# A change to a kernel

A Trainium2 kernel in raw Bass. Each change is traced through the code before it is run; then its result is given, and at the end why.

## The inputs

The reference program's inputs, by name, type and shape:

~~~text
x: float32 [6250, 256]
src: int32 [100000]
dst: int32 [100000]
edge_type_8: int32 [100000]
node_type_4: int32 [6250]
L0_gnn_k_linears: float32 [4, 256, 256]
L0_gnn_q_linears: float32 [4, 256, 256]
L0_gnn_v_linears: float32 [4, 256, 256]
L0_gnn_a_linears: float32 [4, 256, 256]
L0_gnn_relation_att: float32 [8, 4, 64, 64]
L0_gnn_relation_msg: float32 [8, 4, 64, 64]
L0_gnn_relation_pri: float32 [8, 4]
L0_gnn_skip: float32 [4]
L0_mix_Wq: float32 [256, 256]
L0_mix_Wk: float32 [256, 256]
L0_mix_Wv: float32 [256, 256]
L0_mix_Wm: float32 [256, 256]
L0_mix_W1: float32 [512, 512]
L0_mix_W2: float32 [512, 256]
L0_mix_g1: float32 [256]
L0_mix_b1: float32 [256]
L0_mix_g2: float32 [256]
L0_mix_b2: float32 [256]
L0_ffn_attention_mask: float32 [8, 1, 1, 512]
L0_ffn_wr: float32 [256, 1]
L0_ffn_br: float32 [1]
L0_ffn_w1: float32 [256, 1024]
L0_ffn_b1: float32 [1024]
L0_ffn_w2: float32 [1024, 256]
L0_ffn_b2: float32 [256]
~~~

## The kernel

This version passes the check below. Parts that the changes do not touch are left out, as marked.

~~~python
import numpy as np
import concourse.bass as bass
from concourse import mybir
f32, i32, i16, bf16 = mybir.dt.float32, mybir.dt.int32, mybir.dt.int16, mybir.dt.bfloat16
ALU = mybir.AluOpType
ACT = mybir.ActivationFunctionType
AX = mybir.AxisListType
P = 128
N, E, C = 6250, 100000, 256
NT = -(-N // P)
NP = NT * P
LAST = N - (NT - 1) * P
GT = 4
NG = -(-NT // GT)
CC = C // P
H, DK = 4, 64
R, T = 8, 4
GT2 = 2
TW = GT2 * P
CH = 256
HALF = CH // P
NCH = E // CH + (1 if E % CH else 0) + NT - 1
CG = -(-NCH // P)
NCP = CG * P
EP, EF = 125, 800
EPAD = E + CH
BIG = 1e30
LN_EPS, ATT_EPS = 1e-5, 1e-6
FF = 4 * C
FC = FF // P
KK = int(0.5 * N) - 1
AW = C + H
def tiles_of(g):
    return list(range(g * GT, min(NT, (g + 1) * GT)))
class Engine:
    def __init__(self, nc, eng, name):
        self.e, self.sem, self.count, self.seen = eng, nc.alloc_semaphore("done_" + name), 0, {}
    def need(self, *tokens):
        for tok in tokens:
            if tok is None:
                continue
            sem, value = tok
            if self.seen.get(id(sem), 0) < value:
                self.e.wait_ge(sem, value)
                self.seen[id(sem)] = value
    def mark(self, ins):
        self.count += 1
        ins.then_inc(self.sem, 1)
        return (self.sem, self.count)
class Slot:
    def __init__(self, nc, name):
        self.sem, self.value, self.last = nc.alloc_semaphore("dma_" + name), 0, None
    def start(self, eng, ins_of, *tokens):
        eng.need(self.last, *tokens)
        self.value += 16
        ins_of().then_inc(self.sem, 16)
        self.last = (self.sem, self.value)
        return self.last
class Banks:
    def __init__(self, banks):
        self.banks, self.free, self.at = banks, [None] * len(banks), -1
    def take(self, pe):
        self.at = (self.at + 1) % len(self.banks)
        pe.need(self.free[self.at])
        return self.at, self.banks[self.at]
def sort_edges(nc, d_dst, d_row, d_sorted, d_place, d_total, room, iota_row, iota_p, pool, unsorted, *ready):
    G = nc.gpsimd
    BLOCKS = -(-E // P)
    NODES = NP + P
    NF = NODES // P
    work, dma = nc.alloc_semaphore("sort_work"), nc.alloc_semaphore("sort_dma")
    lo = 0
    def part(*shape, dt=None):
        nonlocal lo
        n = int(np.prod(shape))
        ap = room[:, lo:lo + n]
        lo += n
        ap = ap if dt is None else ap.bitcast(dt)
        return ap if len(shape) == 1 else ap.rearrange("p (a b) -> p a b", a=shape[0])
    before, same = part(P), part(2, P)
    other, places, places2 = part(P), part(NF), part(NF)
    d_col, r_col, node, place, moved, target = (part(1) for _ in range(6))
    node_i, target_i = part(1, dt=i32), part(1, dt=i32)
    assert lo <= room.shape[1]
    def step(ins):
        ins.then_inc(work, 1)
        G.wait_ge(work, 1)
        G.sem_clear(work)
    def move(*dmas):
        for i, ins_of in enumerate(dmas):
            ins_of().then_inc(dma, 16)
            G.wait_ge(dma, 16 * (i + 1))
        G.dma_reset(range(dma.num, dma.num + 1))
        G.sem_clear(dma)
    def at_index(i):
        return bass.IndirectOffsetOnAxis(ap=i, axis=0)
# ... lines 97 to 134 left out
        step(G.tensor_tensor(out=moved, in0=moved, in1=a[:, NF - 1:NF], op=ALU.add))
        move(lambda: G.dma_start(d_total[:, :], moved),
             lambda: G.dma_start(other, d_total.rearrange("(o e) u -> o (e u)", o=1).to_broadcast([P, P])))
        step(G.tensor_tensor(out=other, in0=other, in1=before, op=ALU.mult))
# ... lines 139 to 148 left out
def build(nc, x, src, dst, etype, ntype, kW, qW, vW, aW, att, msg, pri, skip, mWq, mWk, mWv, mWm,
          mW1, mW2, g1, b1, g2, b2, wr, br, fw1, fb1, fw2, fb2, out):
    pe, act, dve = Engine(nc, nc.tensor, "pe"), Engine(nc, nc.scalar, "act"), Engine(nc, nc.vector, "dve")
    pool, sp = Engine(nc, nc.gpsimd, "pool"), Engine(nc, nc.sync, "sp")
    V, A, G, TE = nc.vector, nc.scalar, nc.gpsimd, nc.tensor
    d_dst = nc.dram_tensor("edge_dst", (EPAD, 1), f32)
    d_row = nc.dram_tensor("edge_row", (EPAD, 1), f32)
    d_sorted = [nc.dram_tensor("sorted_" + q, (EPAD, 1), f32) for q in ("dst", "row")]
    d_place = nc.dram_tensor("next_place", (NP + P, 1), f32)
    d_total = nc.dram_tensor("block_total", (P, 1), f32)
    d_rel = nc.dram_tensor("chunk_rel", (NCP, CH), bf16)
    d_off = nc.dram_tensor("chunk_off", (2, NCP), i16)
    d_base = nc.dram_tensor("base", (NP, C), f32)
    d_ktab = nc.dram_tensor("k_table", (NP * R, C), f32)
    d_vtab = nc.dram_tensor("v_table", (NP * R, C), f32)
    ARENA, E_SIZE = 53200, 5400
    arena = nc.alloc_sbuf_tensor("arena", [P, ARENA], f32)
    at = [0]
    def room(n):
        lo = at[0]
        at[0] += n
        assert at[0] <= ARENA, at[0]
        return lo
    def view(lo, n, pat=None, dt=None, **kw):
        ap = arena[:, lo:lo + n]
        if dt is not None:
            ap = ap.bitcast(dt)
        return ap.rearrange(pat, **kw) if pat else ap
    xT = view(room(CC * NP), CC * NP, "p (c n) -> p c n", c=CC)
    lo_big = room((NT + 1) * AW)
    q_all = view(lo_big, (NT + 1) * C)
    acc = view(lo_big, (NT + 1) * AW)
    lo_S = room(H * NCP * HALF)
# ... lines 182 to 185 left out
    ident, iota_row, ones = view(room(P), P), view(room(P), P), view(room(P), P)
    iota_p = view(room(1), 1)
# ... lines 188 to 193 left out
    lo_B = room(ARENA - at[0])
    B_SIZE = ARENA - lo_B
    banks = [nc.alloc_psum_tensor(f"bank{i}", [P, 512], f32) for i in range(8)]
    fg, bg = Banks(banks[0:3]), Banks(banks[3:6])
    allb = Banks(banks[0:6])
# ... lines 199 to 201 left out
    t_id = dve.mark(V.tensor_scalar(ident, iota_row, iota_p, None, ALU.is_equal))
    t_one = dve.mark(V.memset(ones, 1.0))
    def transpose(dst_ps, src_ap):
        return TE.transpose(dst_ps, src_ap, ident)
# ... lines 206 to 208 left out
        for _ in range(4):
# ... lines 210 to 218 left out
    sm = [small]
    def tiny(n, dt=None):
        lo = sm[0]
        sm[0] += n
        assert sm[0] <= small + 1000
        ap = arena[:, lo:lo + n]
        return ap if dt is None else ap.bitcast(dt)
# ... lines 226 to 234 left out
    def ln_stats(tile_aps, tok):
        n = len(tile_aps)
        dve.need(tok)
        ts = []
        for i, ap in enumerate(tile_aps):
            ts.append(dve.mark(V.bn_stats(stats[:, i, :], ap)))
        for i in range(n):
            dve.need(ts[i])
            t = dve.mark(V.bn_aggr(mv[:, i, :], stats[:, i, :]))
        dve.need(t)
        t = dve.mark(V.tensor_scalar(var[:, 0:n], mv[:, 0:n, 1], LN_EPS, None, ALU.add))
        return rsqrt(var[:, 0:n], rstd[:, 0:n], nt_tmp[:, 0:n], n, t)
    s_small = [Slot(nc, f"small{i}") for i in range(8)]
    nsm = [0]
    def load_small(dst_ap, src_ap, *tok):
        nsm[0] += 1
        return s_small[nsm[0] % 8].start(sp, lambda: nc.sync.dma_start(dst_ap, src_ap, allow_slow_non_contiguous=True), *tok)
    lo = lo_B
    Wt = view(lo, T * CC * C, "p (t c n) -> p t c n", t=T, c=CC); lo += T * CC * C
    BD = view(lo, CC * R * P, "p (c r n) -> p c r n", c=CC, r=R); lo += CC * R * P
    lo_M = lo
    M = view(lo, T * CC * TW, "p (t c n) -> p t c n", t=T, c=CC); lo += T * CC * TW
    zT = view(lo, CC * TW, "p (c n) -> p c n", c=CC); lo += CC * TW
    tabs = [view(lo + i * R * C, R * C, "p (r n) -> p r n", r=R) for i in range(2)]; lo += 2 * R * C
    ntr = [view(lo + i * TW, TW, dt=i32) for i in range(2)]; lo += 2 * TW
    assert lo <= lo_B + B_SIZE
    Wq = view(lo_S, T * CC * C, "p (t c n) -> p t c n", t=T, c=CC)
    lo = lo_E
    NX = 3
    xs = [view(lo + i * GT * C, GT * C, "p (t n) -> p t n", t=GT) for i in range(NX)]; lo += NX * GT * C
    xns = [view(lo + i * GT * C, GT * C, "p (t n) -> p t n", t=GT) for i in range(2)]; lo += 2 * GT * C
    b2row = view(lo, C); lo += C
    assert lo <= lo_E + E_SIZE
    sx = [Slot(nc, f"x{i}") for i in range(NX)]
    sbase = [Slot(nc, f"base{i}") for i in range(2)]
    t_zero = dve.mark(V.memset(xs[(NG - 1) % NX][:, :, :], 0.0))
    t_b2 = load_small(b2row, b2.rearrange("(o n) -> o n", o=1).to_broadcast([P, C]))
    x_free = [None] * NX
    x_free[(NG - 1) % NX] = t_zero
    def load_x(g):
        i = g % NX
        ts = tiles_of(g)
        if g < NG - 1:
            return sx[i].start(sp, lambda: nc.sync.dma_start(
                xs[i][:, 0:len(ts), :], x[g * 512:g * 512 + len(ts) * P, :].rearrange("(t p) n -> p t n", p=P)), x_free[i])
        return sx[i].start(sp, lambda: nc.sync.dma_start(xs[i][0:LAST, 0, :], x[g * 512:N, :]), x_free[i])
    tx = [None] * NG
    for g in range(NX):
        tx[g] = load_x(g) if not (g == (NG - 1) % NX) else sx[g].start(sp, lambda: nc.sync.dma_start(
            xs[g][:, :, :], x[g * 512:(g + 1) * 512, :].rearrange("(t p) n -> p t n", p=P)), t_zero)
    t_Wk = [load_small(Wt[:, t, :, :], kW[t].rearrange("(c p) n -> p c n", p=P)) for t in range(T)]
    t_Wq = [load_small(Wq[:, t, :, :], qW[t].rearrange("(c p) n -> p c n", p=P)) for t in range(T)]
    xn_free = [None, None]
    pe_read = [None, None]
    t_xT = [None] * NG
    for g in range(NG):
        ts = tiles_of(g)
        n = len(ts)
        xb, xnb = xs[g % NX], xns[g % 2]
        if g == NG - 1:
            dve.need(x_free[g % NX])
            tz = dve.mark(V.memset(xb[:, 0, :], 0.0))
            x_free[g % NX] = tz
            tx[g] = load_x(g)
        t = ln_stats([xb[:, i, :] for i in range(n)], tx[g])
        dve.need(t, xn_free[g % 2], pe_read[g % 2])
        for i in range(n):
            t = dve.mark(V.tensor_scalar(xnb[:, i, :], xb[:, i, :], mv[:, i, 0:1], rstd[:, i:i + 1], ALU.subtract, ALU.mult))
        pe.need(t, t_id)
        for c in range(CC):
            k, bank = allb.take(pe)
            for i in range(n):
                ins = transpose(bank[:, i * P:(i + 1) * P], xnb[:, i, c * P:(c + 1) * P])
            tp = pe.mark(ins)
            act.need(tp)
            t_xT[g] = allb.free[k] = act.mark(A.copy(xT[:, c, g * 512:g * 512 + n * P], bank[:, 0:n * P]))
        pe_read[g % 2] = tp
        pool.need(t, t_b2)
        tb = pool.mark(G.tensor_tensor(out=xb[:, 0:n, :], in0=xb[:, 0:n, :], in1=xnb[:, 0:n, :], op=ALU.add))
        xn_free[g % 2] = tb
        pool.need(tb)
        tb = pool.mark(G.tensor_tensor(out=xb[:, 0:n, :], in0=xb[:, 0:n, :],
                                       in1=b2row.unsqueeze(1).to_broadcast([P, n, C]), op=ALU.add))
        x_free[g % NX] = sbase[g % 2].start(sp, lambda: nc.sync.dma_start(
            d_base[g * 512:g * 512 + n * P, :].rearrange("(t p) n -> p t n", p=P), xb[:, 0:n, :]), tb)
        if g + NX < NG - 1:
            tx[g + NX] = load_x(g + NX)
    t_base_all = [s.last for s in sbase]
    E_free = [xn_free[0], xn_free[1], tp] + t_base_all
    def load_blocks(rel, *tok):
        dve.need(*tok)
        tz = dve.mark(V.memset(BD[:, :, :, :], 0.0))
        toks = []
        for c in range(CC):
            for h2 in range(2):
                toks.append(load_small(BD[h2 * DK:(h2 + 1) * DK, c, :, h2 * DK:(h2 + 1) * DK],
                                       rel[:, 2 * c + h2, :, :].rearrange("r d e -> d r e"), tz))
        return toks
    tb4 = load_blocks(att)
    for c in range(CC):
        for h2 in range(2):
            t_pri = load_small(priP[h2 * DK:(h2 + 1) * DK, c, :],
                               pri.rearrange("r (h o) -> h o r", o=1)[2 * c + h2].to_broadcast([DK, R]))
            tb4.append(t_pri)
    pe.need(*tb4)
    for c in range(CC):
        for r0 in range(0, R, 4):
            k, bank = allb.take(pe)
            for r in range(r0, r0 + 4):
                ins = transpose(bank[:, (r - r0) * P:(r - r0 + 1) * P], BD[:, c, r, :])
            tp = pe.mark(ins)
            dve.need(tp, *tb4)
            for r in range(r0, r0 + 4):
                t_att = dve.mark(V.tensor_scalar(BD[:, c, r, :], bank[:, (r - r0) * P:(r - r0 + 1) * P],
                                                 priP[:, c, r:r + 1], float(1.0 / np.sqrt(DK)), ALU.mult, ALU.mult))
            allb.free[k] = t_att
    s_nt = [Slot(nc, f"ntype{i}") for i in range(2)]
    s_tab = [Slot(nc, f"table{i}") for i in range(2)]
    tab_last = []
    def make_table(bk, table, t_w, with_q, t_free, evac, steps):
        nt_free, m_free, z_free, tab_free = [None, None], t_free, None, [None, None]
        k_tile = 0
        for g in range(-(-NT // GT2)):
            n = min(GT2, NT - g * GT2)
            w = n * P
            valid = min(N - g * TW, w)
            row = ntr[g % 2]
            tn = s_nt[g % 2].start(sp, lambda: nc.sync.dma_start(
                row[:, 0:valid], ntype[g * TW:g * TW + valid].rearrange("(o n) -> o n", o=1).to_broadcast([P, valid])), nt_free[g % 2])
            if valid < w:
                dve.need(nt_free[g % 2])
                tm = dve.mark(V.memset(row[:, valid:w], 0))
                dve.need(tm)
            dve.need(tn, t_xT[g * GT2 // GT], m_free)
            for t in range(T):
                tm = dve.mark(V.scalar_tensor_tensor(
                    out=M[:, t, :, 0:w], in0=row[:, 0:w].unsqueeze(1).to_broadcast([P, CC, w]), scalar=float(t),
                    in1=xT[:, :, g * TW:g * TW + w], op0=ALU.is_equal, op1=ALU.mult))
            nt_free[g % 2] = tm
            yield
            pe.need(tm, *t_w)
            for oc in range(CC):
                k, bank = bk.take(pe)
                for i in range(T * CC):
                    t, c = divmod(i, CC)
                    ins = TE.matmul(bank[:, 0:w], lhsT=Wt[:, t, c, oc * P:(oc + 1) * P], rhs=M[:, t, c, 0:w],
                                    start=i == 0, stop=i == T * CC - 1)
                    if i == 3 and steps:
                        yield
                tp = pe.mark(ins)
                act.need(tp, z_free)
                tz = bk.free[k] = act.mark(A.copy(zT[:, oc, 0:w], bank[:, 0:w]))
            if with_q:
                for i4 in range(n):
                    k, bank = bk.take(pe)
                    for i in range(T * CC):
                        t, c = divmod(i, CC)
                        ins = TE.matmul(bank[:, 0:C], lhsT=M[:, t, c, i4 * P:(i4 + 1) * P], rhs=Wq[:, t, c, :],
                                        start=i == 0, stop=i == T * CC - 1)
                    tp = pe.mark(ins)
                    act.need(tp)
                    t_q = bk.free[k] = act.mark(A.copy(q_all[:, (g * GT2 + i4) * C:(g * GT2 + i4 + 1) * C], bank[:, 0:C]))
            m_free = tp
            yield
            pe.need(tz)
            for i4 in range(n):
                tile = g * GT2 + i4
                tb = tabs[k_tile % 2]
                te = []
                for c in range(CC):
                    for half in range(2):
                        k, bank = bk.take(pe)
                        tp = pe.mark(TE.matmul(bank[:, :], lhsT=zT[:, c, i4 * P:(i4 + 1) * P],
                                               rhs=BD[:, c, half * 4:half * 4 + 4, :], start=True, stop=True))
                        o, i_ = tb[:, half * 4:half * 4 + 4, c * P:(c + 1) * P], bank[:, :].rearrange("p (r n) -> p r n", r=4)
                        if evac == "both" and half:
                            dve.need(tp, tab_free[k_tile % 2])
                            t_e = dve.mark(V.tensor_copy(o, i_))
                        else:
                            act.need(tp, tab_free[k_tile % 2])
                            t_e = act.mark(A.copy(o, i_))
                        bk.free[k] = t_e
                        te.append(t_e)
                    if steps:
                        yield
                tab_free[k_tile % 2] = s_tab[k_tile % 2].start(sp, lambda: nc.sync.dma_start(
                    table[tile * P * R:(tile + 1) * P * R, :].rearrange("(p r) n -> p (r n)", r=R),
                    tb.rearrange("p r n -> p (r n)")), *te)
                k_tile += 1
                yield
            z_free = tp
        tab_last[:] = [tab_free[0], tab_free[1], m_free, z_free, nt_free[0], nt_free[1], tm]
        if with_q:
            tab_last.append(t_q)
    lo = lo_E
    ed_i = view(lo, EF, dt=i32)[0:EP, :]; lo += EF
    ed = view(lo, EF)[0:EP, :]; lo += EF
    es_i = view(lo, EF, dt=i32)[0:EP, :]; lo += EF
    et_i = view(lo, EF, dt=i32)[0:EP, :]; lo += EF
    junk = view(lo, EF // 2, dt=bf16)[0:EP, :]; lo += EF // 2
    cnt = view(lo, NT + 1)[0:EP, :]; lo += NT + 1
    nxt_i, nxt = view(lo, 1, dt=i32)[0:EP, :], view(lo + 1, 1)[0:EP, :]; lo += 2
    lo_sort = lo
    t_d = load_small(ed_i, dst.rearrange("(p f) -> p f", p=EP), *E_free)
    t_s = load_small(es_i, src.rearrange("(p f) -> p f", p=EP), *E_free)
    t_t = load_small(et_i, etype.rearrange("(p f) -> p f", p=EP), *E_free)
    dve.need(*E_free)
    t = dve.mark(V.memset(nxt_i, 2 ** 24))
    t_n = load_small(nxt_i[0:EP - 1, :], dst.rearrange("(p f) -> p f", p=EP)[1:EP, 0:1], t)
# ... lines 444 to 456 left out
    t2 = dve.mark(V.memset(padv[:, 2:4], 0.0))
# ... lines 458 to 463 left out
    NB = NT
# ... lines 465 to 468 left out
    k, bank = allb.take(pe)
    tp = pe.mark(TE.matmul(bank[:, 0:NB + 1], lhsT=ones[0:EP, :], rhs=cnt, start=True, stop=True))
# ... lines 471 to 511 left out
    t_off = load_small(offr[0:1, :], d_off.rearrange("o (n u) -> u (o n)", u=1), t_c)
    lo = lo_E
# ... lines 514 to 533 left out
    t_rel = load_small(d_rel.rearrange("(g p) e -> p g e", p=P), rel_bf[:, :, :], t_rb)
# ... lines 535 to 540 left out
    NQ = 4
# ... lines 542 to 558 left out
    CR = [view(b_ + i * NCP, NCP)[0:H, :] for b_ in (lo_S + 3072, lo) for i in range(2)]
    lo += 2 * NCP
    assert lo <= lo_E + E_SIZE
    def to_rows(dst_row, src_pg, *tok):
        pe.need(*tok)
        k, bank = allb.take(pe)
        for g in range(CG):
            ins = transpose(bank[0:H, g * P:(g + 1) * P], src_pg(g))
        tp = pe.mark(ins)
        dve.need(tp)
        allb.free[k] = dve.mark(V.tensor_copy(dst_row, bank[0:H, :]))
        return allb.free[k]
# ... lines 571 to 587 left out
    for r_ in (brkA, brkB, eqp, eqn):
        t_cr = dve.mark(V.tensor_scalar(r_, r_, -1.0, BIG, ALU.add, ALU.mult))
    t_qz = dve.mark(V.memset(q_all[:, NT * C:(NT + 1) * C], 0.0))
    for _ in make_table(allb, d_ktab, t_Wk + t_Wq + [t_att], True, None, "both", False):
        pass
    k_done = list(tab_last)
    def background():
        tw_ = [load_small(Wt[:, t, :, :], vW[t].rearrange("(c p) n -> p c n", p=P), *k_done) for t in range(T)]
        tb_ = load_blocks(msg, *k_done)
        yield
        yield from make_table(bg, d_vtab, tw_ + tb_, False, None, "act", True)
        v_done.extend(tab_last)
        yield from mix()
    v_done = []
    mix_done = []
    def elu1(o, ps, tmp, tok, free):
        dve.need(tok, free)
        t = dve.mark(V.tensor_scalar(tmp, ps, 0.0, None, ALU.min))
        act.need(t)
        t = act.mark(A.activation(tmp, tmp, ACT.Exp))
        dve.need(t)
        return dve.mark(V.scalar_tensor_tensor(out=o, in0=ps, scalar=0.0, in1=tmp, op0=ALU.max, op1=ALU.add))
    def mix():
        lo = lo_B
        WKV = view(lo, CC * 2 * C, "p (c n) -> p c n", c=CC); lo += CC * 2 * C
        WQ = view(lo, CC * C, "p (c n) -> p c n", c=CC); lo += CC * C
        WM = view(lo, CC * C, "p (c n) -> p c n", c=CC); lo += CC * C
# ... lines 615 to 617 left out
        QT = view(lo, CC * 512, "p (c n) -> p c n", c=CC); lo += CC * 512
        KVB = view(lo, CC * P, "p (c n) -> p c n", c=CC); lo += CC * P
        KSB = view(lo, CC * P, "p (c n) -> p c n", c=CC); lo += CC * P
# ... lines 621 to 624 left out
        base = view(lo, GT * C, "p (t n) -> p t n", t=GT); lo += GT * C
# ... lines 626 to 629 left out
        VX = P + 1
        Vb = [view(lo_h + 4 * C + i * CC * VX, CC * VX, "p (c n) -> p c n", c=CC) for i in range(2)]
        tw_ = [load_small(WKV[:, :, 0:C], mWk.rearrange("(c p) n -> p c n", p=P), *v_done),
               load_small(WKV[:, :, C:2 * C], mWv.rearrange("(c p) n -> p c n", p=P), *v_done),
               load_small(WQ, mWq.rearrange("(c p) n -> p c n", p=P), *v_done),
               load_small(WM, mWm.rearrange("(c p) n -> p c n", p=P), *v_done),
               load_small(W1, mW1.rearrange("(c p) n -> p c n", p=P), *v_done),
               load_small(W2, mW2.rearrange("(c p) n -> p c n", p=P), *v_done),
# ... lines 638 to 644 left out
        HM = 32
# ... lines 646 to 767 left out
    lo = lo_E
    NR = 5
    ring = [view(lo + i * HALF * C, HALF * C, "p (j n) -> p j n", j=HALF) for i in range(NR)]; lo += NR * HALF * C
    lo_E2 = lo
    RB = 4
# ... lines 773 to 780 left out
    got = {}
    def gather(i, table):
        g, c = divmod(i, P)
        s = i % NR
        toks = []
        for j in range(HALF):
            toks.append(s_ring[s][j].start(pool, lambda: G.indirect_dma_start(
                ring[s][:, j, :], None, table[:, :], bass.IndirectOffsetOnAxis(ap=idxE[:, g, j, c:c + 1], axis=0)),
                t_edge, t_cr, ring_free[s], *tabtok))
        got[i] = toks
    work = background()
    spent = [0]
    def advance(n):
        for _ in range(n):
            next(work, None)
    tabtok[:] = k_done
    LOOK = NR - 1
    relB_free = [None, None]
    t_relB = [None, None]
    def load_relB(kb):
        s = kb % 2
        n = min(RB, NCH - kb * RB)
        t_relB[s] = s_relB[s].start(sp, lambda: nc.sync.dma_start(
            relB[s][:, 0:n, :], d_rel[kb * RB:kb * RB + n, :].rearrange("(o k) e -> o (k e)", o=1).to_broadcast([P, n * CH])),
            t_rel, t_edge, t_cr, relB_free[s])
# ... lines 806 to 811 left out
    reg_batch = {}
    def offsets(i, row, eng, limit):
        if i % 8 == 0:
            n = min(8, NCP - i)
            _, vals = nc.values_load_multi_w_load_instructions(
                offr[0:1, row * NCP + i:row * NCP + i + n], engines=[eng], min_val=0, max_val=limit,
                skip_runtime_bounds_check_because="a chunk's tile is at most the number of tiles")
            reg_batch[eng] = vals
        return reg_batch[eng][i % 8]
    def make_oh(i):
        s, b = i % 3, (i // RB) % 2
        dve.need(t_relB[b], oh_free[s])
        t_oh[i] = dve.mark(V.tensor_scalar(oh[s], relB[b][:, i % RB, :], iota_p, None, ALU.is_equal))
        if i % RB == RB - 1 or i == NCH - 1:
            relB_free[b] = t_oh[i]
            if (i // RB + 2) * RB < NCH:
                load_relB(i // RB + 2)
    make_oh(0)
    make_oh(1)
    pe.need(t_off, t_qz, *k_done)
    STEPS1 = 1
    t_sc = t_cr
    for i in range(NCH):
        g, c = divmod(i, P)
        if i + LOOK < NCH:
            gather(i + LOOK, d_ktab)
        k, bank = fg.take(pe)
        off = offsets(i, 0, mybir.EngineType.PE, NT * C)
        pe.need(t_oh[i])
        for j in range(HALF):
            ins = TE.matmul(bank[:, j * C:(j + 1) * C], lhsT=oh[i % 3][:, j * P:(j + 1) * P],
                            rhs=q_all[:, bass.ds(off, C)], start=True, stop=True)
        oh_free[i % 3] = tp = pe.mark(ins)
        if i + 2 < NCH:
# ... lines 846 to 859 left out
    tz = dve.mark(V.memset(S_all[:, :, CG - 1, :, lastc:P], 0.0))
    lo = lo_E2
    F = [view(lo + i * CH, CH) for i in range(4)]; lo += 4 * CH
    LM = view(lo, CG * H, "p (g h) -> p g h", g=CG); lo += CG * H
    FM = view(lo, CG * H, "p (g h) -> p g h", g=CG); lo += CG * H
# ... lines 865 to 876 left out
    n_ = 0
# ... lines 878 to 889 left out
    allb = Banks(banks[0:2])
    allb.free = list(fg.free[0:2])
    t1 = to_rows(rLM, lambda g: LM[:, g, :], t)
    t2 = to_rows(rFM, lambda g: FM[:, g, :], t)
# ... lines 894 to 903 left out
        k, bank = allb.take(pe)
        for g in range(CG):
            ins = TE.transpose(bank[:, g * H:(g + 1) * H], r_[:, g * P:(g + 1) * P], ident[0:H, 0:H])
        tp = pe.mark(ins)
# ... lines 908 to 911 left out
    n_ = 0
# ... lines 913 to 930 left out
    lo = lo_E2
# ... lines 932 to 940 left out
    def finish_chunk(i, k, bank, tp):
        nonlocal t_acc
        off = offsets(i, 1, mybir.EngineType.DVE, NT * AW)
        dve.need(tp, t_acc)
        t_acc = fg.free[k] = dve.mark(V.tensor_tensor(out=acc[:, bass.ds(off, AW)], in0=acc[:, bass.ds(off, AW)], in1=bank[:, 0:AW], op=ALU.add))
# ... lines 946 to 962 left out
        k, bank = fg.take(pe)
# ... lines 964 to 971 left out
    for _ in work:
        pass
    ALLB = Banks(banks)
    ALLB.free = [t_acc] * 8
    pe.need(t_acc, *mix_done)
    done = [t_acc, tp, t_a] + mix_done
    lo = lo_B
# ... lines 979 to 992 left out
    lo = lo_S
# ... lines 994 to 1010 left out
    for ty in range(1, T):
# ... lines 1012 to 1016 left out
    lo = lo_E
    ag = view(lo, GT * C, "p (t n) -> p t n", t=GT); lo += GT * C
    x1 = [view(lo + i * GT * C, GT * C, "p (t n) -> p t n", t=GT) for i in range(2)]; lo += 2 * GT * C
    MA = view(lo, CC * T * P, "p (t c n) -> p t c n", t=T, c=CC); lo += CC * T * P
# ... lines 1021 to 1027 left out
    x1_free, nt_free = list([t_acc] * 2), [t_acc] * 2
# ... lines 1029 to 1034 left out
        ts = tiles_of(g)
# ... lines 1036 to 1038 left out
        valid = min(N - g * 512, w)
        rows_d = d_base[g * 512:g * 512 + w, :].rearrange("(t p) n -> p t n", p=P)
        tb_ = s_b2[s].start(sp, lambda: nc.sync.dma_start(x1[s][:, 0:n, :], rows_d), x1_free[s], *done)
        tn = s_nt2[s].start(sp, lambda: nc.sync.dma_start(
            ntr2[s][:, 0:valid], ntype[g * 512:g * 512 + valid].rearrange("(o n) -> o n", o=1).to_broadcast([P, valid])), nt_free[s], *done)
# ... lines 1044 to 1051 left out
        for i4 in range(n):
# ... lines 1053 to 1056 left out
        for i4 in range(n):
# ... lines 1058 to 1078 left out
        nt_free[s] = tm
        t = ln_stats([x1[s][:, i, :] for i in range(n)], t)
        dve.need(t, ag_free)
        for i4 in range(n):
# ... lines 1083 to 1097 left out
        k, bank = ALLB.take(pe)
        for i4 in range(n):
# ... lines 1100 to 1102 left out
        tp = pe.mark(ins)
        dve.need(tp, *tf_)
        t_w = ALLB.free[k] = dve.mark(V.tensor_scalar(wS[:, ts[0]:ts[0] + n], bank[:, 0:n], brP, None, ALU.add))
# ... lines 1106 to 1118 left out
    lo = lo_S2
# ... lines 1120 to 1122 left out
    tri = view(lo, P); lo += P
# ... lines 1124 to 1131 left out
    def count(src, thr_ap, op, tok):
        dve.need(tok)
        t = dve.mark(V.tensor_scalar(cmpv, src, thr_ap, None, op, ALU.add, accum_out=cntp))
        pe.need(t)
        k, bank = ALLB.take(pe)
        tp = pe.mark(TE.matmul(bank[:, 0:1], lhsT=ones, rhs=cntp, start=True, stop=True))
        dve.need(tp)
        return k, bank
    def largest(src, tok):
        dve.need(tok)
        t = dve.mark(V.memset(thr, 0.0))
        for bit in range(15, -1, -1):
            dve.need(t)
            t = dve.mark(V.tensor_scalar(cand, thr, float(1 << bit), None, ALU.add))
            k, bank = count(src, cand, ALU.is_ge, t)
            t = ALLB.free[k] = dve.mark(V.tensor_scalar(keep, bank[:, 0:1], float(KK), float(1 << bit), ALU.is_ge, ALU.mult))
            dve.need(t)
            t = dve.mark(V.tensor_tensor(out=thr, in0=thr, in1=keep, op=ALU.add))
        return t
# ... lines 1151 to 1161 left out
    k, bank = count(klo, thr, ALU.is_gt, t)
# ... lines 1163 to 1166 left out
    t_tri = dve.mark(V.tensor_scalar(tri, iota_row, iota_p, None, ALU.is_gt))
    pe.need(t, t_tri)
    k, bank = ALLB.take(pe)
    TE.matmul(bank[:, 0:NT], lhsT=tri, rhs=eqm, start=True, stop=True)
    tp = pe.mark(TE.matmul(bank[:, 64:64 + NT], lhsT=ones, rhs=eqm, start=True, stop=True))
# ... lines 1172 to 1185 left out
    lo = lo_E
# ... lines 1187 to 1193 left out
        ts = tiles_of(g)
# ... lines 1195 to 1198 left out
        tb_ = s_b4[s].start(sp, lambda: nc.sync.dma_start(xb2[s][:, 0:n, :], rows_d), x2_free[s], *x1_all, ag_free, tp)
        for oc in range(FC):
# ... lines 1201 to 1207 left out
        for i4 in range(n):
# ... lines 1209 to 1223 left out
_INS = ["x", "src", "dst", "edge_type_8", "node_type_4", "L0_gnn_k_linears", "L0_gnn_q_linears", "L0_gnn_v_linears",
# ... lines 1225 to 1227 left out
def kernel(**inputs):
# ... lines 1229 to 1233 left out
    for name in _INS:
        a = _np.ascontiguousarray(inputs[name])
        arrays["in_" + name] = a
        args.append(nc.dram_tensor("in_" + name, a.shape, mybir.dt.from_np(a.dtype), kind="ExternalInput").ap())
    o = nc.dram_tensor("out_x", (N, C), f32, kind="ExternalOutput").ap()
# ... lines 1239 to 1242 left out
~~~

## The check

Each version is built for the chip and then run in the instruction-level simulator with its race detector on. The run must end, and the outputs must be finite and agree with the reference within bounds. A version can fail by a data race, a semaphore race, a deadlock, NaN or inf, wrong values, a read of memory that it has not written, or a refusal by the build. The simulator fills memory that was never written with NaN and refuses most reads of bytes that still belong to an earlier tile.

## Change 1, to the kernel above

~~~diff
--- before.py
+++ after.py
@@ -15,8 +15,8 @@
 CC = C // P
 H, DK = 4, 64
 R, T = 8, 4
-GT2 = 2
-TW = GT2 * P
+NTS = (N + T * (P - 1)) // P
+KQV = 3 * C
 CH = 256
 HALF = CH // P
 NCH = E // CH + (1 if E % CH else 0) + NT - 1
@@ -160,6 +160,9 @@
     d_off = nc.dram_tensor("chunk_off", (2, NCP), i16)
     d_base = nc.dram_tensor("base", (NP, C), f32)
     d_ktab = nc.dram_tensor("k_table", (NP * R, C), f32)
+    d_xn = nc.dram_tensor("xn", (NP, C), f32)
+    d_kqv = nc.dram_tensor("kqv", (NP, KQV), f32)
+    d_slot = nc.dram_tensor("node_of_slot", (NTS * P, 1), f32)
     d_vtab = nc.dram_tensor("v_table", (NP * R, C), f32)
     ARENA, E_SIZE = 53200, 5400
     arena = nc.alloc_sbuf_tensor("arena", [P, ARENA], f32)
@@ -250,15 +253,35 @@
         nsm[0] += 1
         return s_small[nsm[0] % 8].start(sp, lambda: nc.sync.dma_start(dst_ap, src_ap, allow_slow_non_contiguous=True), *tok)
     lo = lo_B
-    Wt = view(lo, T * CC * C, "p (t c n) -> p t c n", t=T, c=CC); lo += T * CC * C
+    W = [view(lo + c * T * KQV, T * KQV) for c in range(CC)]; lo += CC * T * KQV
     BD = view(lo, CC * R * P, "p (c r n) -> p c r n", c=CC, r=R); lo += CC * R * P
-    lo_M = lo
-    M = view(lo, T * CC * TW, "p (t c n) -> p t c n", t=T, c=CC); lo += T * CC * TW
-    zT = view(lo, CC * TW, "p (c n) -> p c n", c=CC); lo += CC * TW
+    NGX, NKQV = 4, 3
+    xg = [view(lo + i * C, C) for i in range(NGX)]; lo += NGX * C
+    xgT = [view(lo + i * C, C, "p (c n) -> p c n", c=CC) for i in range(2)]; lo += 2 * C
+    kqv = [view(lo + i * KQV, KQV) for i in range(NKQV)]; lo += NKQV * KQV
+    assert lo <= lo_B + B_SIZE
+    lo = lo_B
     tabs = [view(lo + i * R * C, R * C, "p (r n) -> p r n", r=R) for i in range(2)]; lo += 2 * R * C
-    ntr = [view(lo + i * TW, TW, dt=i32) for i in range(2)]; lo += 2 * TW
-    assert lo <= lo_B + B_SIZE
-    Wq = view(lo_S, T * CC * C, "p (t c n) -> p t c n", t=T, c=CC)
+    NZ = 3
+    zin = [view(lo + i * C, C) for i in range(NZ)]; lo += NZ * C
+    zT = [view(lo + i * C, C, "p (c n) -> p c n", c=CC) for i in range(2)]; lo += 2 * C
+    assert lo <= lo_B + CC * T * KQV
+    lo = lo_S
+    tri = view(lo, P); lo += P
+    ntN, ntN_i = view(lo, P)[0:NT, :], view(lo + P, P, dt=i32)[0:NT, :]; lo += 2 * P
+    ntP = view(lo, NT); lo += NT
+    is_t, before, colsum, colend = (view(lo + i * T * NT, T * NT, "p (t j) -> p t j", t=T) for i in range(4)); lo += 4 * T * NT
+    t_cnt, t_tiles, t_first, t_end = (view(lo + i * T, T) for i in range(4)); lo += 4 * T
+    t_ti = view(lo, T, dt=i32); lo += T
+    slot, slot_i = view(lo, NT), view(lo + NT, NT, dt=i32); lo += 2 * NT
+    node_f = view(lo, NT); lo += NT
+    padN = view(lo, P)[0:NTS, :]; lo += P
+    slotN = view(lo, P)[0:NTS, :]; lo += P
+    node_i = view(lo, NTS, dt=i32); lo += NTS
+    w_off, w_cmp = view(lo, NTS), view(lo + NTS, NTS); lo += 2 * NTS
+    w_off_i = view(lo, NTS // 2, dt=i16); lo += NTS // 2
+    zero22 = view(lo, KQV); lo += KQV
+    assert lo <= lo_S + 3072
     lo = lo_E
     NX = 3
     xs = [view(lo + i * GT * C, GT * C, "p (t n) -> p t n", t=GT) for i in range(NX)]; lo += NX * GT * C
@@ -268,6 +291,10 @@
     sx = [Slot(nc, f"x{i}") for i in range(NX)]
     sbase = [Slot(nc, f"base{i}") for i in range(2)]
     t_zero = dve.mark(V.memset(xs[(NG - 1) % NX][:, :, :], 0.0))
+    dve.need(t_zero)
+    t = dve.mark(V.memset(ntN_i, T))
+    t_n = [load_small(ntN_i[0:NT - 1, :], ntype[0:(NT - 1) * P].rearrange("(j p) -> j p", p=P), t),
+           load_small(ntN_i[NT - 1:NT, 0:LAST], ntype[(NT - 1) * P:N].rearrange("(o p) -> o p", o=1), t)]
     t_b2 = load_small(b2row, b2.rearrange("(o n) -> o n", o=1).to_broadcast([P, C]))
     x_free = [None] * NX
     x_free[(NG - 1) % NX] = t_zero
@@ -282,9 +309,74 @@
     for g in range(NX):
         tx[g] = load_x(g) if not (g == (NG - 1) % NX) else sx[g].start(sp, lambda: nc.sync.dma_start(
             xs[g][:, :, :], x[g * 512:(g + 1) * 512, :].rearrange("(t p) n -> p t n", p=P)), t_zero)
-    t_Wk = [load_small(Wt[:, t, :, :], kW[t].rearrange("(c p) n -> p c n", p=P)) for t in range(T)]
-    t_Wq = [load_small(Wq[:, t, :, :], qW[t].rearrange("(c p) n -> p c n", p=P)) for t in range(T)]
+    t_W = [load_small(W[c].rearrange("p (t m) -> p t m", t=T)[:, :, i * C:(i + 1) * C],
+                      w_[:, c * P:(c + 1) * P, :].rearrange("t p n -> p t n"))
+           for i, w_ in enumerate((kW, qW, vW)) for c in range(CC)]
+    t_pad = dve.mark(V.memset(padN, float(N)))
+    t_z22 = dve.mark(V.memset(zero22, 0.0))
+    t_pad = load_small(d_slot.rearrange("(j p) u -> j (p u)", p=P), padN, t_pad)
+    t_z22 = load_small(d_kqv[N:NP, :], zero22[0:NP - N, :], t_z22)
+    dve.need(*t_n)
+    t = dve.mark(V.tensor_copy(ntN, ntN_i))
+    t_tri = dve.mark(V.tensor_scalar(tri, iota_row, iota_p, None, ALU.is_gt))
+    pe.need(t, t_id, t_tri, t_one)
+    k, bank = allb.take(pe)
+    tp = pe.mark(TE.transpose(bank[:, 0:NT], ntN, ident[0:NT, 0:NT]))
+    dve.need(tp)
+    allb.free[k] = t = dve.mark(V.tensor_copy(ntP, bank[:, 0:NT]))
+    dve.need(t)
+    for ty in range(T):
+        t = dve.mark(V.tensor_scalar(is_t[:, ty, :], ntP, float(ty), None, ALU.is_equal))
+    pe.need(t)
+    k, bank = allb.take(pe)
+    TE.matmul(bank[:, 0:T * NT], lhsT=tri, rhs=is_t, start=True, stop=True)
+    k2, bank2 = allb.take(pe)
+    tp = pe.mark(TE.matmul(bank2[:, 0:T * NT], lhsT=ones, rhs=is_t, start=True, stop=True))
+    dve.need(tp)
+    t = dve.mark(V.tensor_copy(before, bank[:, 0:T * NT].rearrange("p (t j) -> p t j", t=T)))
+    t2 = allb.free[k] = allb.free[k2] = dve.mark(V.tensor_copy(colsum, bank2[:, 0:T * NT].rearrange("p (t j) -> p t j", t=T)))
+    dve.need(t2)
+    for ty in range(T):
+        t = dve.mark(V.tensor_tensor_scan(out=colend[:, ty, :], data0=colsum[:, ty, :], data1=colsum[:, ty, :], initial=0.0,
+                                          op0=ALU.add, op1=ALU.bypass))
+    dve.need(t)
+    t = dve.mark(V.tensor_scalar(t_ti, colend[:, :, NT - 1], float(P - 1), None, ALU.add))
+    dve.need(t)
+    t = dve.mark(V.tensor_scalar(t_ti, t_ti, int(np.log2(P)), None, ALU.arith_shift_right))
+    dve.need(t)
+    t = dve.mark(V.tensor_copy(t_tiles, t_ti))
+    dve.need(t)
+    t = dve.mark(V.tensor_tensor_scan(out=t_end, data0=t_tiles, data1=t_tiles, initial=0.0, op0=ALU.add, op1=ALU.bypass))
+    dve.need(t)
+    t = dve.mark(V.tensor_tensor(out=t_first, in0=t_end, in1=t_tiles, op=ALU.subtract))
+    t2 = dve.mark(V.tensor_tensor(out=colend, in0=colend, in1=colsum, op=ALU.subtract))
+    dve.need(t, t2)
+    t = dve.mark(V.tensor_scalar(t_first, t_first, float(P), None, ALU.mult))
+    t2 = dve.mark(V.tensor_tensor(out=colend, in0=colend, in1=before, op=ALU.add))
+    dve.need(t, t2)
+    t = dve.mark(V.tensor_tensor(out=colend, in0=colend, in1=t_first.unsqueeze(2).to_broadcast([P, T, NT]), op=ALU.add))
+    dve.need(t)
+    t = dve.mark(V.tensor_tensor(out=colend, in0=colend, in1=is_t, op=ALU.mult))
+    dve.need(t)
+    t = dve.mark(V.tensor_reduce(slot, colend.rearrange("p t j -> p j t"), AX.X, ALU.add))
+    dve.need(t)
+    t_slot = dve.mark(V.tensor_copy(slot_i, slot))
+    t_nf = pool.mark(G.iota(node_f, [[P, NT]], base=0, channel_multiplier=1, allow_small_or_imprecise_dtypes=True))
+    t = dve.mark(V.tensor_scalar(w_off, iota_row[:, 0:NTS], t_end[:, 0:1], None, ALU.is_ge))
+    for ty in range(1, T - 1):
+        t2 = dve.mark(V.tensor_scalar(w_cmp, iota_row[:, 0:NTS], t_end[:, ty:ty + 1], None, ALU.is_ge))
+        dve.need(t, t2)
+        t = dve.mark(V.tensor_tensor(out=w_off, in0=w_off, in1=w_cmp, op=ALU.add))
+        dve.need(t)
+    t_woff = dve.mark(V.tensor_scalar(w_off_i, w_off, float(KQV), None, ALU.mult))
+    s_slot = [Slot(nc, f"slot{i}") for i in range(4)]
+    def place_nodes(j):
+        rows = P if j < NT - 1 else LAST
+        s_slot[j % 4].start(pool, lambda: G.indirect_dma_start(
+            d_slot[:, :], bass.IndirectOffsetOnAxis(ap=slot_i[0:rows, j:j + 1], axis=0), node_f[0:rows, j:j + 1], None),
+            t_slot, t_nf, t_pad)
     xn_free = [None, None]
+    s_xn = [Slot(nc, f"xn{i}") for i in range(2)]
     pe_read = [None, None]
     t_xT = [None] * NG
     for g in range(NG):
@@ -297,7 +389,7 @@
             x_free[g % NX] = tz
             tx[g] = load_x(g)
         t = ln_stats([xb[:, i, :] for i in range(n)], tx[g])
-        dve.need(t, xn_free[g % 2], pe_read[g % 2])
+        dve.need(t, xn_free[g % 2], pe_read[g % 2], s_xn[g % 2].last)
         for i in range(n):
             t = dve.mark(V.tensor_scalar(xnb[:, i, :], xb[:, i, :], mv[:, i, 0:1], rstd[:, i:i + 1], ALU.subtract, ALU.mult))
         pe.need(t, t_id)
@@ -309,6 +401,10 @@
             act.need(tp)
             t_xT[g] = allb.free[k] = act.mark(A.copy(xT[:, c, g * 512:g * 512 + n * P], bank[:, 0:n * P]))
         pe_read[g % 2] = tp
+        s_xn[g % 2].start(sp, lambda: nc.sync.dma_start(
+            d_xn[g * 512:g * 512 + n * P, :].rearrange("(t p) n -> p t n", p=P), xnb[:, 0:n, :]), t)
+        for j in ts:
+            place_nodes(j)
         pool.need(t, t_b2)
         tb = pool.mark(G.tensor_tensor(out=xb[:, 0:n, :], in0=xb[:, 0:n, :], in1=xnb[:, 0:n, :], op=ALU.add))
         xn_free[g % 2] = tb
@@ -320,7 +416,8 @@
         if g + NX < NG - 1:
             tx[g + NX] = load_x(g + NX)
     t_base_all = [s.last for s in sbase]
-    E_free = [xn_free[0], xn_free[1], tp] + t_base_all
+    t_xn_all = [s.last for s in s_xn]
+    E_free = [xn_free[0], xn_free[1], tp] + t_base_all + t_xn_all
     def load_blocks(rel, *tok):
         dve.need(*tok)
         tz = dve.mark(V.memset(BD[:, :, :, :], 0.0))
@@ -348,84 +445,108 @@
                 t_att = dve.mark(V.tensor_scalar(BD[:, c, r, :], bank[:, (r - r0) * P:(r - r0 + 1) * P],
                                                  priP[:, c, r:r + 1], float(1.0 / np.sqrt(DK)), ALU.mult, ALU.mult))
             allb.free[k] = t_att
-    s_nt = [Slot(nc, f"ntype{i}") for i in range(2)]
+    t_sl = load_small(slotN, d_slot.rearrange("(j p) u -> j (p u)", p=P), *[q.last for q in s_slot])
+    pe.need(t_sl)
+    k, bank = allb.take(pe)
+    tp = pe.mark(TE.transpose(bank[:, 0:NTS], slotN, ident[0:NTS, 0:NTS]))
+    act.need(tp)
+    t_node = allb.free[k] = act.mark(A.copy(node_i, bank[:, 0:NTS]))
+    s_xg = [Slot(nc, f"xg{i}") for i in range(NGX)]
+    s_kqv = [Slot(nc, f"kqv{i}") for i in range(NKQV)]
+    xg_free, xgT_free = [None] * NGX, [None] * 2
+    t_xgT, t_kqv = {}, {}
+    def at_nodes(s):
+        return bass.IndirectOffsetOnAxis(ap=node_i[:, s:s + 1], axis=0)
+    def gather_x(s):
+        s_xg[s % NGX].start(pool, lambda: G.indirect_dma_start(xg[s % NGX], None, d_xn[:, :], at_nodes(s)),
+                            t_node, xg_free[s % NGX], *t_xn_all)
+    def turn_x(s):
+        pe.need(s_xg[s % NGX].last)
+        k, bank = allb.take(pe)
+        for c in range(CC):
+            ins = transpose(bank[:, c * P:(c + 1) * P], xg[s % NGX][:, c * P:(c + 1) * P])
+        tp = xg_free[s % NGX] = pe.mark(ins)
+        act.need(tp, xgT_free[s % 2])
+        t_xgT[s] = allb.free[k] = act.mark(A.copy(xgT[s % 2], bank[:, 0:C].rearrange("p (c n) -> p c n", c=CC)))
+    for s in range(NGX - 1):
+        gather_x(s)
+    turn_x(0)
+    pe.need(t_woff, *t_W)
+    for s in range(NTS):
+        if s + NGX - 1 < NTS:
+            gather_x(s + NGX - 1)
+        if s + 1 < NTS:
+            turn_x(s + 1)
+        if s % 8 == 0:
+            _, w_at = nc.values_load_multi_w_load_instructions(
+                w_off_i[0:1, s:min(NTS, s + 8)], engines=[mybir.EngineType.PE], min_val=0, max_val=(T - 1) * KQV,
+                skip_runtime_bounds_check_because="a type is below T")
+        out_ = kqv[s % NKQV]
+        pe.need(t_xgT[s])
+        for lo_, n_ in ((0, 2 * C), (2 * C, C)):
+            k, bank = allb.take(pe)
+            for c in range(CC):
+                ins = TE.matmul(bank[:, 0:n_], lhsT=xgT[s % 2][:, c, :], rhs=W[c][:, lo_:][:, bass.ds(w_at[s % 8], n_)],
+                                start=c == 0, stop=c == CC - 1)
+            tp = pe.mark(ins)
+            act.need(tp, s_kqv[s % NKQV].last)
+            t = allb.free[k] = act.mark(A.copy(out_[:, lo_:lo_ + n_], bank[:, 0:n_]))
+        xgT_free[s % 2] = tp
+        s_kqv[s % NKQV].start(pool, lambda: G.indirect_dma_start(d_kqv[:, :], at_nodes(s), out_, None), t, t_z22)
+    t_kqv_all = [q.last for q in s_kqv]
+    w_free = [tp]
+    t_q = load_small(q_all[:, 0:NT * C].rearrange("p (j n) -> p j n", j=NT),
+                     d_kqv[:, C:2 * C].rearrange("(j p) n -> p j n", p=P), *t_kqv_all)
+    s_zin = [Slot(nc, f"zin{i}") for i in range(NZ)]
     s_tab = [Slot(nc, f"table{i}") for i in range(2)]
     tab_last = []
-    def make_table(bk, table, t_w, with_q, t_free, evac, steps):
-        nt_free, m_free, z_free, tab_free = [None, None], t_free, None, [None, None]
-        k_tile = 0
-        for g in range(-(-NT // GT2)):
-            n = min(GT2, NT - g * GT2)
-            w = n * P
-            valid = min(N - g * TW, w)
-            row = ntr[g % 2]
-            tn = s_nt[g % 2].start(sp, lambda: nc.sync.dma_start(
-                row[:, 0:valid], ntype[g * TW:g * TW + valid].rearrange("(o n) -> o n", o=1).to_broadcast([P, valid])), nt_free[g % 2])
-            if valid < w:
-                dve.need(nt_free[g % 2])
-                tm = dve.mark(V.memset(row[:, valid:w], 0))
-                dve.need(tm)
-            dve.need(tn, t_xT[g * GT2 // GT], m_free)
-            for t in range(T):
-                tm = dve.mark(V.scalar_tensor_tensor(
-                    out=M[:, t, :, 0:w], in0=row[:, 0:w].unsqueeze(1).to_broadcast([P, CC, w]), scalar=float(t),
-                    in1=xT[:, :, g * TW:g * TW + w], op0=ALU.is_equal, op1=ALU.mult))
-            nt_free[g % 2] = tm
+    def make_table(bk, table, col, t_rel, evac, steps):
+        zin_free, zT_free, t_zT = [None] * NZ, [None] * 2, {}
+        def fetch(j):
+            s_zin[j % NZ].start(sp, lambda: nc.sync.dma_start(zin[j % NZ], d_kqv[j * P:(j + 1) * P, col:col + C]),
+                                zin_free[j % NZ], *w_free, *t_kqv_all)
+        def turn(j):
+            pe.need(s_zin[j % NZ].last)
+            k, bank = bk.take(pe)
+            for c in range(CC):
+                ins = transpose(bank[:, c * P:(c + 1) * P], zin[j % NZ][:, c * P:(c + 1) * P])
+            tp = zin_free[j % NZ] = pe.mark(ins)
+            act.need(tp, zT_free[j % 2], *w_free)
+            t_zT[j] = bk.free[k] = act.mark(A.copy(zT[j % 2], bank[:, 0:C].rearrange("p (c n) -> p c n", c=CC)))
+        for j in range(NZ):
+            fetch(j)
+        turn(0)
+        for j in range(NT):
+            tb = tabs[j % 2]
+            te = []
+            if j + 1 < NT:
+                turn(j + 1)
+            if j + NZ < NT:
+                fetch(j + NZ)
+            if steps:
+                yield
+            pe.need(t_zT[j], *t_rel)
+            for c in range(CC):
+                for half in range(2):
+                    k, bank = bk.take(pe)
+                    tp = pe.mark(TE.matmul(bank[:, :], lhsT=zT[j % 2][:, c, :],
+                                           rhs=BD[:, c, half * 4:half * 4 + 4, :], start=True, stop=True))
+                    o, i_ = tb[:, half * 4:half * 4 + 4, c * P:(c + 1) * P], bank[:, :].rearrange("p (r n) -> p r n", r=4)
+                    if evac == "both" and half:
+                        dve.need(tp, s_tab[j % 2].last, *w_free)
+                        t_e = dve.mark(V.tensor_copy(o, i_))
+                    else:
+                        act.need(tp, s_tab[j % 2].last)
+                        t_e = act.mark(A.copy(o, i_))
+                    bk.free[k] = t_e
+                    te.append(t_e)
+                if steps:
+                    yield
+            zT_free[j % 2] = tp
+            s_tab[j % 2].start(sp, lambda: nc.sync.dma_start(
+                table[j * P * R:(j + 1) * P * R, :].rearrange("(p r) n -> p (r n)", r=R), tb.rearrange("p r n -> p (r n)")), *te)
             yield
-            pe.need(tm, *t_w)
-            for oc in range(CC):
-                k, bank = bk.take(pe)
-                for i in range(T * CC):
-                    t, c = divmod(i, CC)
-                    ins = TE.matmul(bank[:, 0:w], lhsT=Wt[:, t, c, oc * P:(oc + 1) * P], rhs=M[:, t, c, 0:w],
-                                    start=i == 0, stop=i == T * CC - 1)
-                    if i == 3 and steps:
-                        yield
-                tp = pe.mark(ins)
-                act.need(tp, z_free)
-                tz = bk.free[k] = act.mark(A.copy(zT[:, oc, 0:w], bank[:, 0:w]))
-            if with_q:
-                for i4 in range(n):
-                    k, bank = bk.take(pe)
-                    for i in range(T * CC):
-                        t, c = divmod(i, CC)
-                        ins = TE.matmul(bank[:, 0:C], lhsT=M[:, t, c, i4 * P:(i4 + 1) * P], rhs=Wq[:, t, c, :],
-                                        start=i == 0, stop=i == T * CC - 1)
-                    tp = pe.mark(ins)
-                    act.need(tp)
-                    t_q = bk.free[k] = act.mark(A.copy(q_all[:, (g * GT2 + i4) * C:(g * GT2 + i4 + 1) * C], bank[:, 0:C]))
-            m_free = tp
-            yield
-            pe.need(tz)
-            for i4 in range(n):
-                tile = g * GT2 + i4
-                tb = tabs[k_tile % 2]
-                te = []
-                for c in range(CC):
-                    for half in range(2):
-                        k, bank = bk.take(pe)
-                        tp = pe.mark(TE.matmul(bank[:, :], lhsT=zT[:, c, i4 * P:(i4 + 1) * P],
-                                               rhs=BD[:, c, half * 4:half * 4 + 4, :], start=True, stop=True))
-                        o, i_ = tb[:, half * 4:half * 4 + 4, c * P:(c + 1) * P], bank[:, :].rearrange("p (r n) -> p r n", r=4)
-                        if evac == "both" and half:
-                            dve.need(tp, tab_free[k_tile % 2])
-                            t_e = dve.mark(V.tensor_copy(o, i_))
-                        else:
-                            act.need(tp, tab_free[k_tile % 2])
-                            t_e = act.mark(A.copy(o, i_))
-                        bk.free[k] = t_e
-                        te.append(t_e)
-                    if steps:
-                        yield
-                tab_free[k_tile % 2] = s_tab[k_tile % 2].start(sp, lambda: nc.sync.dma_start(
-                    table[tile * P * R:(tile + 1) * P * R, :].rearrange("(p r) n -> p (r n)", r=R),
-                    tb.rearrange("p r n -> p (r n)")), *te)
-                k_tile += 1
-                yield
-            z_free = tp
-        tab_last[:] = [tab_free[0], tab_free[1], m_free, z_free, nt_free[0], nt_free[1], tm]
-        if with_q:
-            tab_last.append(t_q)
+        tab_last[:] = [s_tab[0].last, s_tab[1].last, tp]
     lo = lo_E
     ed_i = view(lo, EF, dt=i32)[0:EP, :]; lo += EF
     ed = view(lo, EF)[0:EP, :]; lo += EF
@@ -588,14 +709,13 @@
     for r_ in (brkA, brkB, eqp, eqn):
         t_cr = dve.mark(V.tensor_scalar(r_, r_, -1.0, BIG, ALU.add, ALU.mult))
     t_qz = dve.mark(V.memset(q_all[:, NT * C:(NT + 1) * C], 0.0))
-    for _ in make_table(allb, d_ktab, t_Wk + t_Wq + [t_att], True, None, "both", False):
+    for _ in make_table(allb, d_ktab, 0, [t_att], "both", False):
         pass
     k_done = list(tab_last)
     def background():
-        tw_ = [load_small(Wt[:, t, :, :], vW[t].rearrange("(c p) n -> p c n", p=P), *k_done) for t in range(T)]
         tb_ = load_blocks(msg, *k_done)
         yield
-        yield from make_table(bg, d_vtab, tw_ + tb_, False, None, "act", True)
+        yield from make_table(bg, d_vtab, 2 * C, tb_, "act", True)
         v_done.extend(tab_last)
         yield from mix()
     v_done = []
@@ -828,7 +948,7 @@
                 load_relB(i // RB + 2)
     make_oh(0)
     make_oh(1)
-    pe.need(t_off, t_qz, *k_done)
+    pe.need(t_off, t_qz, t_q, *k_done)
     STEPS1 = 1
     t_sc = t_cr
     for i in range(NCH):
~~~

### Trace

1. The hunks, in order.
   - Constants: `GT2`, `TW` go; `NTS`, `KQV` come.
   - DRAM: `d_xn`, `d_kqv`, `d_slot`.
   - SBUF: `W`, `xg`, `xgT`, `kqv` in `lo_B`; `tabs`, `zin`, `zT` aliased on `W`; type-sort scratch in `lo_S`; `lo_M`, `M`, `ntr`, `Wt`, `Wq` go.
   - `ntN_i` loads; weight loads; slot computation; `place_nodes` with `s_slot`.
   - The x loop gains `s_xn` stores; `E_free` grows.
   - Node gather, projection, scatter to `d_kqv`, then `t_q`.
   - `make_table` reads `zin` from `d_kqv`; `background` loses its weight load; `pe.need` gains `t_q`.

2. Sizes. N=6250 gives NT=49, LAST=106, NG=13, NP=6272. `NTS = (6250+508)//128 = 52`. The sum of ceil(n_t/128) over four types cannot exceed that. The `lo_S` scratch runs 128+256+49+784+16+4+98+49+128+128+52+104+26+768 = 2590 columns, below 3072. `node_i` lies at 1640..1692, inside the 2048 columns `Wq` held until the k table. The `lo_B` block ends at 6144+2048+1024+512+2304 = 12032 against 11264 before. The known large regions take 35040 of 53200; the rest is partly left out, but the growth is 768 columns.

3. Are the type numbers written before use? `memset(ntN_i, T)` is followed by two loads that wait on it: rows 0..47, then row 48 columns 0..105. `dve.need(*t_n)` precedes the copy, and the transpose waits on the copy and `t_id`. Invalid nodes carry type 4, so `is_t` is 0 for them.

4. Slot arithmetic. `tri[p,m] = m>p`, so `matmul(lhsT=tri, rhs=is_t)` counts earlier partitions. The scan minus `colsum` is the exclusive column prefix, and `t_first*128` the type's start. `t_ti` is count+127 shifted right by 7 on int32. Each dependent DVE step has a `dve.need`: the paired updates end in `dve.need(t, t2)`, and `before` is covered by the later token `t2`, since DVE is FIFO. The two ungrouped matmuls write different banks; PE matmuls complete in order, so the mark on the second covers both.

5. `place_nodes`. For j=0..47 rows=128, for j=48 rows=106; indices are unique and below 6656. Each scatter waits on `t_slot`, `t_nf` and `t_pad`, the pad fill of `d_slot`. Four are in flight, each on its own semaphore, to disjoint words. `slotN` is loaded after all four `last` tokens. Unfilled slots read 6250.

6. Is row 6250 of `d_xn` written? For g=12, n=1, `xb[:, 0, :]` is zeroed, rows 0..105 loaded, and all 128 rows of `xnb` stored to 6144..6271. Row 6250 is (0-0)*rstd = 0. Gathers wait on `t_xn_all`. Reuse of `xnb` waits on `s_xn[g % 2].last`, and `E_free` includes these stores.

7. Projection ring. At s=0 `gather_x(3)` takes slot 3 and `turn_x(1)` fills `xgT[1]`. At s=20 `gather_x(23)` takes slot 3, freed by `turn_x(19)`; `turn_x(21)` writes `xgT[1]`, freed by the matmuls of s=19. At s=51 neither is issued. `kqv[s % 3]` is rewritten after `act.need(tp, s_kqv[s % NKQV].last)`. The scatter waits on the second ACT copy, and ACT is FIFO.

8. Dynamic weight slice. `w_off` is 0..3, times 768 at most 2304, which fits int16. The slice from 512 leaves 2560 columns, and 2304+256 = 2560. `pe.need(t_woff, *t_W)` precedes the first register load. The column order k, q, v matches `lo_` 0 and 512, and `t_q` reads `C:2 * C`.

9. Do padding slots collide in `d_kqv`? Every pad writes row 6250. The Trainium skill's DMA page warns that duplicates in one indirect scatter go out separately and one lands. Each pad row is 0 times W, so any winner is zero. `t_z22` zeroes rows 6250..6271 and every scatter waits on it. Between scatters: with 13 tiles per type the padded tiles are 12, 25, 38 and 51. Scatter 15 waits for scatter 12 on slot 0, so 12 and 25 are ordered. With a type of 1536 nodes or fewer the total is 51, and tiles 50 and 51 may both write row 6250, on slots 2 and 0, with nothing between them. The values agree; whether the detector resolves that overlap depends on data and on its view of indirect addresses. This stays open as a possible B.

10. Aliasing of `zin`, `zT`, `tabs` on `W`. They end at 4096+768+512 = 5376, below 6144, clear of `BD`. `fetch`, `turn` and the evacuations all wait on `*w_free`, the last projection matmul. `fetch(0)` also waits on all kqv scatters.

11. Table ring. At j=0 `turn(1)` runs, then `fetch(3)` into `zin[0]` waits on `zin_free[0]` from `turn(0)`. At j=24 `turn(25)` writes `zT[1]`, freed by j=23. At j=48 nothing is fetched. `tabs` reuse waits on `s_tab[j % 2].last`.

12. The v table starts with fresh `zin_free` and `zT_free`. Can it overwrite k data? SP has already waited on `te` of j=48, which follows `turn(48)`. `zT[0]` is rewritten after a new PE token that follows all k matmuls. `bg.free` starts as None, yet the k table used the same banks; the removed `tw_` wait once covered that. Now `load_blocks(msg, *k_done)` makes DVE wait for the table stores and SP wait for `tz`, so `zin` arrives only after every k evacuation. `pe.need(t_off, t_qz, t_q, *k_done)` closes it as well.

13. `q_all` is filled earlier than before, ahead of edge preparation. Lines 444 to 587 are partly left out, so any scratch use of `lo_big`, or of the removed name `lo_M`, cannot be seen. `t_qz` writes columns beyond `NT * C`, disjoint from `t_q`.

14. Pace and cycles. The v table yields 4 per tile, 196, against 247 before; `for _ in work` drains the rest. SP waits on pool scatters only after the x stores that pool needs have been issued, so no cycle appears. `v_done` is both `s_tab` tokens and `tp`, which cover `zin`, `BD` and `tabs`. Fourteen semaphores are added net.

15. Weighing. No printed line gives a certain fault. The riskiest new access is the scatter into `d_kqv` with repeated row 6250; the zero rows of `d_xn`, the wait on `t_z22` and slot reuse after three tiles close it, except for padded tiles one or two apart. Second is the early write of `q_all` against unseen scratch. The forecast is a pass, with a data race as the main alternative.

Verdict before the run: it passes the check (chance of passing: 69 in 100).

### Result

The version failed with a data race.

~~~text
RaceCondition: Single-core race (core 0)
WRITE(kqv) without proper synchronization with prior op WRITE(kqv) that updates dma_kqv1 to 272, but this WRITE only waited on dma_kqv1 >= 256. Both are SDMA packets (numbered per (queue, engine) ring, over the whole run, in the order their producers registered them): prior is packets on SWDGE queue 0 (qPoolDynamic) engines 14,15 (#150 on engine 0); current is packets on SWDGE queue 0 (qPoolDynamic) engines 0,1,2,3,4,5,6,7,8,9,10,11,12,13,14,15 (#151 on engine 0): the two DMAs spray these bytes over their engines differently (or the simulator does not know which engine moves which byte of one  [cut]
Prior Instruction I-4047 :  PL DMACopy out=[dt.float32@kqv_set:[[768, 6272], [1, 768]]] in=[dt.float32@arena_set+50509:[[53200, 128], [1, 768]], dt.int32@arena_set+27233:[[53200, 128], [1, 1]], R[Pool_last_index_4045]] queue=qPoolDynamic mode=Copy oob_is_err=True cce_op=AluOpType.bypass single_packet=False ant_dge_precooked=False  update:S[dma_kqv1]+=16
Current Instruction I-4091 :  PL DMACopy out=[dt.float32@kqv_set:[[768, 6272], [1, 768]]] in=[dt.float32@arena_set+51277:[[53200, 128], [1, 768]], dt.int32@arena_set+27234:[[53200, 128], [1, 1]], R[Pool_last_index_4089]] queue=qPoolDynamic mode=Copy oob_is_err=True cce_op=AluOpType.bypass single_packet=False ant_dge_precooked=False  update:S[dma_kqv2]+=16
~~~

## Trying a fix

Step 9 found it. `node_i` columns 27233 and 27234 are tiles 49 and 50; `dma_kqv1` at 272 is scatter 49, `dma_kqv2` scatter 50. A likely total of 50 tiles moves the repeated row 6250 one pair earlier. Each scatter needs its predecessor's completion.

~~~diff
--- before.py
+++ after.py
@@ -493,5 +493,6 @@
             t = allb.free[k] = act.mark(A.copy(out_[:, lo_:lo_ + n_], bank[:, 0:n_]))
         xgT_free[s % 2] = tp
-        s_kqv[s % NKQV].start(pool, lambda: G.indirect_dma_start(d_kqv[:, :], at_nodes(s), out_, None), t, t_z22)
+        s_kqv[s % NKQV].start(pool, lambda: G.indirect_dma_start(d_kqv[:, :], at_nodes(s), out_, None),
+                              t, t_z22, s_kqv[(s - 1) % NKQV].last)
     t_kqv_all = [q.last for q in s_kqv]
     w_free = [tp]
~~~

Scatter 50 now waits for `dma_kqv1` at 272, and scatter 51 for scatter 50, so every pair of writes to row 6250 is ordered through the chain. The first scatter gets None, and no scatter depends on a later pool instruction, so no deadlock appears. No space or semaphore is added. Repeated rows inside one scatter remain, all zero. The main risk is a later race, hidden until now, in the left-out edge stage or the tables. Chance of passing: 84 in 100.

The patched version passed the check.

The pass confirms that ordering neighbouring scatters ends the reported race. It does not confirm the tile total, and the patched version was not run on a chip. The chain also orders pairs that share no row, and gives up overlap between scatters. "`node_i` columns 27233 and 27234" are arena columns; in `node_i` they are 49 and 50. "every pair of writes" holds between scatters, not for pads inside one.

## Why change 1 failed

The Trainium skill's DMA page gives the rule: two DMAs that write the same bytes are not ordered unless the second waits for the completion of the first. Before the change, the printed table stores went to separate rows, so none shared a dummy row. Only the checker objects: row 6250 of `d_xn` is zero, pads write zeros over the zeros of `t_z22`, and no read precedes completion of all scatters, so any winner leaves zeros. The added wait orders the writes and satisfies the check, but changes no stored value. This was not run on a chip.

The trace in hindsight. Step 9 had the fault in hand and step 15 let it go. Step 9 found row 6250 shared and "nothing between them" for tiles 50 and 51, then left the matter open, saying "The values agree" and doubting what the detector resolves. A race detector compares accesses, not values; equal values settle only whether the result is harmed.

Step 9 also took 13 tiles per type as the main case. That needs all four counts above 1536, while the mean is 6250/4 = 1562.5, only 26.5 higher. Its statement that with a type of 1536 nodes or fewer "the total is 51" is false as a rule: counts of 1500, 1500, 1625 and 1625 use 12+12+13+13 = 50 tiles. `NTS` is an upper bound of 52. Whenever fewer tiles are used, the spare ones are all pads and stand at the end. With 50 used, tiles 50 and 51 are whole pads, and 49 holds pads too if the last type's count is no multiple of 128. Three slots leave scatters one or two tiles apart unordered, so the printed loop showed the race for such counts.

Step 15 therefore ranked a data-dependent race below a pass. The patched version keeps the shared row and orders the scatters that write it, whatever the counts.

To carry over. When padded entries of several indirect scatters share one dummy row, check that any two scatters that can both write it are ordered, for every data distribution, including wholly padded trailing tiles. Equal values make the overlap harmless but do not satisfy a race detector.
